# A change to a kernel

A Trainium2 kernel in raw Bass. Each change is traced through the code before it is run; then its result is given, and at the end why.

## The inputs

From the reference program:

~~~python
kernel_name = 'mk_decoder_preln_d1_seqx_r4_8e9115'
~~~

The reference program's inputs, by name, type and shape:

~~~text
x: float32 [2, 1024, 256]
ctx_1024: float32 [2, 77, 256]
L0_attn_Wc_down: float32 [256, 128]
L0_attn_Wq_up: float32 [128, 256]
L0_attn_Wkv_up: float32 [128, 32]
L0_attn_Wc_proj: float32 [256, 256]
L0_xattn_W_qkv: float32 [256, 768]
L0_xattn_b_qkv: float32 [768]
L0_xattn_W_out: float32 [256, 256]
L0_xattn_b_out: float32 [256]
L0_ffn_gate_w: float32 [14, 256]
L0_ffn_w1: float32 [14, 256, 512]
L0_ffn_b1: float32 [14, 512]
L0_ffn_w2: float32 [14, 512, 256]
L0_ffn_b2: float32 [14, 256]
~~~

## The kernel

This version passes the check below. Parts that the changes do not touch are left out, as marked.

~~~python
from contextlib import ExitStack
import concourse.bass as bass
from concourse import mybir
ALU = mybir.AluOpType
ACT = mybir.ActivationFunctionType
BF16 = mybir.dt.bfloat16
F16 = mybir.dt.float16
U32 = mybir.dt.uint32
I32 = mybir.dt.int32
F32 = mybir.dt.float32
AX_X = mybir.AxisListType.X
P = 128
EPS = 1e-5
CREDIT = 1
BIG = -1.0e30
UP = 64.0
SPLIT = 6
def decoder_layer(nc, x, ctx_in, w_down, w_qup, w_kvup, w_proj, w_qkv, b_qkv, w_out, b_out,
                  gate_w, w1, b1, w2, b2, out):
    B, T, D = x.shape
    S = ctx_in.shape[1]
    E, _, F = w1.shape
    HD = w_kvup.shape[1] // 2
    H = D // HD
    LAT = w_down.shape[1]
    C = D // P
    FC = F // P
    NT = T // P
    N = B * NT
    KQ = SPLIT * HD
    KM = KQ + 3
# ... lines 32 to 35 left out
    SP = 80
    NX = (2 * T * B + E * (P - 1)) // P
    NX += (NX + 1) % 2
    LEVELS = T * B // P
    WPE = C * F
    assert LAT == P and WPE == FC * D and KQ <= 96 and HG * P == 512 and S <= SP
    EARLY = 8
    ZERO = [(k, min(k + 2 * WPE // D, NX)) for k in range(0, NX, 2 * WPE // D)]
    with ExitStack() as stack:
        def sb(name, shape, dt=F32):
            return stack.enter_context(nc.sbuf_tensor(name, shape, dt))
        def sem(name):
            return stack.enter_context(nc.semaphore(name))
        ps = stack.enter_context(nc.psum_tensor("ps", [P, 8, 512], F32))
        def bank(k):
            return ps[:, k, :]
        X = sb("X", [P, N, D])
        WORDS = E * 2 * WPE
        BIGBUF = sb("BIGBUF", [P, WORDS])
        taken = [0]
        def place(shape, dt=F32, src=None):
            count = 1
            for k in shape:
                count *= k
            words = count // 2 if dt == BF16 else count
            flat = BIGBUF[:] if src is None else src[:].rearrange("p n d -> p (n d)")
            piece = flat[:, taken[0]:taken[0] + words]
            taken[0] += words
            assert taken[0] <= flat.shape[1]
            if dt == BF16:
                piece = piece.bitcast(BF16)
            axes = "abcde"[:len(shape)]
            if len(shape) == 1:
                return piece
            return piece.rearrange("p (%s) -> p %s" % (" ".join(axes), " ".join(axes)), **dict(zip(axes, shape)))
        QT = place([N, H, P], BF16)
        QF = place([NT, D + 2 * HD])
        QX = place([2, H, SPLIT, HD], BF16)
        qrest = place([H, HD])
        KX = place([NT, KQ + 16], BF16)
        KX2 = place([B, H, KQ + 16], BF16)[0:S]
        KV2 = place([B, 2 * D])[0:S]
# ... lines 78 to 82 left out
        wqkv = place([C, 3 * D])
        W16 = BIGBUF[:].bitcast(F16).rearrange("p (e m h x) -> p e m h x", e=E, m=2, h=2)
        XN = sb("XN", [P, NT, D])
        XT = sb("XT", [P, C, T])
# ... lines 87 to 90 left out
        STG = [sb("STG", [P, 2 * WPE])[:], XN[:].rearrange("p n d -> p (n d)")]
        XN3 = sb("XN3", [P, N, D])
        taken[0] = 0
        CX = place([B, D], src=XN3)[0:S]
        CT = place([B, C, S], src=XN3)
# ... lines 96 to 101 left out
        bqkv = sb("bqkv", [1, 3 * D])
        wout = sb("wout", [P, C, D])
        bout = sb("bout", [P, D])
        gateT = sb("gateT", [P, C, E])
        b1T = sb("b1T", [P, FC, E])
        ident = sb("ident", [P, P])
        identb = sb("identb", [P, P], BF16)
        mask_ts = sb("mask_ts", [P, P], BF16)
        mask_st = sb("mask_st", [P, P], BF16)
        before = sb("before", [P, P], BF16)
        onesb = sb("onesb", [P, P], BF16)
        ones1 = sb("ones1", [1, P])
        halfneg = sb("halfneg", [P, N])
        stats = sb("stats", [P, NT, 6])
# ... lines 116 to 122 stand in the diff
        MP = sb("MP", [P, 2, 3, H], BF16)
        MT = sb("MT", [3 * H, 2, P], BF16)
# ... lines 125 to 143 stand in the diff
        iotai = sb("iotai", [P, NX], I32)
        iotaf = sb("iotaf", [P, NX])
        cnt = sb("cnt", [P, E])
        tiles = sb("tiles", [P, E])
        earlier = sb("earlier", [P, E, E])
# ... lines 149 to 152 left out
        taken[0] = 0
# ... lines 154 to 163 left out
        HF = XT[:, 0, :].rearrange("p (a f) -> p a f", a=2)
        H16 = XT[:, 1, :].bitcast(F16).rearrange("p (a h f) -> p a h f", a=2, h=2)
        RET = BIGBUF[:, 0:2 * N * D].rearrange("p (k n d) -> p k n d", k=2, n=N)
# ... lines 167 to 176 stand in the diff
        nm_ready, mp_ready = sem("nm_ready"), sem("mp_ready")
        mrows = [sem("mrows_even"), sem("mrows_odd")]
        st_full, p_ready, pv_done = sem("st_full"), sem("p_ready"), sem("pv_done")
        yn_ready, yn_transposed, yt_ready = sem("yn_ready"), sem("yn_transposed"), sem("yt_ready")
        yf_ready, yf_turned = sem("yf_ready"), sem("yf_turned")
        proj_done, x1_ready = sem("proj_done"), sem("x1_ready")
        stored = sem("stored")
        s_small = sem("small_loaded")
        smallT, smallT_ready = sem("small_transposed"), sem("smallT_ready")
# ... lines 186 to 189 left out
        rt = {k: sem("r_" + k) for k in """var_ready rstd_ready xn_ready xn_transposed xt_ready lg_done lg_ready ex_ready
# ... lines 191 to 193 left out
        stg_loaded = [sem("stg_loaded_even"), sem("stg_loaded_odd")]
# ... lines 195 to 254 left out
            for p in range(len(pairs(items[n][1]))):
                pair_at[(n, p)] = len(pair_at)
# ... lines 257 to 264 stand in the diff
                sp.dma_start(CX[:, b, :], ctx_in[b]).then_inc(s["ctx_loaded"], 16)
            for n in range(N):
                sp.wait_ge(mt_ready, n + 1)
                b, i = items[n]
                for k in range(3):
                    sp.dma_start(QT[KQ + k:KQ + k + 1, b * NT + i, :, :],
                                 MT[k * H:(k + 1) * H, n % 2, :]).then_inc(mrows[n % 2], 16)
            sp.wait_ge(zeroed, 16 * len(ZERO))
            sp.wait_ge(v["xn_transposed"], CREDIT + N)
# ... lines 274 to 284 left out
            for first_expert, done, turns in ((EARLY + 2, 2, (E - EARLY - 2) // 2), (0, E - EARLY, EARLY // 2)):
                with sp.Fori(0, turns) as u:
                    for a in range(2):
                        sp.wait_ge(w["hi_ready"], CREDIT + u * 2 + max(done + a - 1, 0))
                        sp.wait_ge(w["lo_ready"], CREDIT + u * 2 + max(done + a - 1, 0))
                        expert = bass.ds(u * 2 + (first_expert + a), 1)
# ... lines 291 to 321 left out
        def _(pool):
            chain = [0]
            def link(ins):
                chain[0] += 1
                ins.then_inc(pool_chain, 1)
                pool.wait_ge(pool_chain, chain[0])
            def stepper(b, base, per):
                local = [0]
                def step(ins):
                    local[0] += 1
                    assert local[0] <= per
                    ins.then_inc(pool_chain, 1)
                    pool.wait_ge(pool_chain, b * per + (base + local[0]))
                return step
# ... lines 336 to 357 left out
            link(nc.gpsimd.affine_select(out=before[:], in_=before[:], compare_op=ALU.is_gt, fill=0.0, base=0,
                                         pattern=[[1, P]], channel_multiplier=-1))
            link(nc.gpsimd.memset(earlier[:], 1.0))
# ... lines 361 to 367 stand in the diff
                for q in (3, 5):
                    nc.gpsimd.tensor_copy(part[q], k)
                link(nc.gpsimd.tensor_copy(part[0], k))
                link(nc.gpsimd.tensor_tensor(krest2[:], k, part[0], ALU.subtract))
                nc.gpsimd.tensor_copy(part[4], krest2[:])
# ... lines 373 to 394 stand in the diff
                else:
                    pool.wait_ge(nm_ready, sum(chunks(i) == 2 for _, i in items[:n + 1]))
# ... lines 397 to 399 left out
                link(nc.gpsimd.tensor_copy(MP[:, n % 2, 0, :], m))
                link(nc.gpsimd.tensor_tensor(mrest[:], m, MP[:, n % 2, 0, :], ALU.subtract))
# ... lines 402 to 407 stand in the diff
                nc.gpsimd.tensor_tensor(rstd[:, :], ve[:, :], halfneg[:, 0:NT], ALU.pow).then_inc(v["rstd_ready"], 1)
                for i in range(NT):
                    q = QF[:, i, 0:D].rearrange("p (h d) -> p h d", h=H)
                    xq = QX[:, i % 2]
                    pool.wait_ge(v["qf_ready"], CREDIT + b * NT + (i + 1))
                    pool.wait_ge(v["qx_ready"], CREDIT + b * NT + i)
                    pool.wait_ge(v["qh_ready"], CREDIT + b * NT + (i + 1))
                    step(nc.gpsimd.tensor_tensor(qrest[:], q, xq[:, :, 0, :], ALU.subtract))
                    pool.wait_ge(v["qm_ready"], CREDIT + b * NT + (i + 1))
# ... lines 417 to 419 left out
            with pool.Fori(0, B) as b:
                step = stepper(b, chain[0], 2 * NT)
                for i in range(NT):
# ... lines 423 to 429 left out
                    nc.gpsimd.tensor_tensor(MP[:, i % 2, 2, :], mrest[:], MP[:, i % 2, 1, :],
                                            ALU.subtract).then_inc(v["mp_ready"], 1)
            chain[0] += B * 2 * NT
            pool.wait_ge(v["qt_ready"], CREDIT + N)
            for k in range(E - EARLY):
# ... lines 435 to 443 stand in the diff
                for k in range(2):
                    nc.gpsimd.indirect_dma_start(XS, bass.IndirectOffsetOnAxis(slot[:, k, n:n + 1], 0), XN3[:, n, :],
# ... lines 446 to 454 left out
        def _(act):
            def apart(a):
                nc.scalar.copy(scratch_act[:, a:a + 1], ones_act[:])
# ... lines 458 to 461 left out
                               .to_broadcast([P, H, 3, HD])).then_inc(sems["qh_ready"], 1)
# ... lines 463 to 473 left out
            for lo, hi in ZERO:
                act.dma_start(XS[lo * P:hi * P].rearrange("(n p) d -> p n d", p=P),
                              STG[0][:, 0:(hi - lo) * D].rearrange("p (n d) -> p n d", d=D)
                              ).then_inc(zeroed, 16)
            act.wait_ge(s["cx_transposed"], CREDIT + 1)
# ... lines 479 to 492 stand in the diff
                    act.wait_ge(s["lat_done"], CREDIT + b * 2)
                    nc.scalar.copy(XT[:, :, i * P:(i + 1) * P],
                                   bank(i % 2)[:, 0:C * P].rearrange("p (c t) -> p c t", c=C)).then_inc(s["xt_ready"], 1)
                    if i % 4 == 3:
# ... lines 497 to 499 left out
                        nc.scalar.copy(LT[:, g * 512:(g + 1) * 512], bank(2)).then_inc(s["lat_ready"], 1)
                for i in range(NT):
                    act.wait_ge(s["qkv_done"], CREDIT + b * NT + (i + 1))
                    act.wait_ge(s["qx_ready"], CREDIT + b * NT)
# ... lines 504 to 509 stand in the diff
                    if n >= 2:
                        act.wait_ge(mrows[n % 2], 48 * (n // 2))
                    r = ring_at[(kind, n, k)]
                    nc.scalar.copy(MT[:, n % 2, :], bank(4 + r % 2).bitcast(BF16)[0:3 * H, 0:P]).then_inc(mt_ready, 1)
# ... lines 514 to 520 left out
                elif kind == "ytr":
# ... lines 522 to 524 left out
                    nc.scalar.copy(YF[:, n % 2, :], bank(6 + n % 2)).then_inc(yf_ready, 1)
                elif kind == "yt":
                    act.wait_ge(yn_transposed, n + 1)
                    if n >= 2:
# ... lines 529 to 534 stand in the diff
                    act.wait_ge(v["q_done"], CREDIT + b * NT)
                    nc.scalar.copy(XT[:, :, i * P:(i + 1) * P],
                                   bank(i % 2)[:, 0:C * P].rearrange("p (c t) -> p c t", c=C)).then_inc(v["xt_ready"], 1)
                for i in range(NT):
                    act.wait_ge(v["q_done"], CREDIT + b * NT + (i + 1))
                    act.wait_ge(v["qx_ready"], CREDIT + b * NT)
                    nc.scalar.copy(QF[:, i, 0:D], bank(3 + i % 2)[:, 0:D]).then_inc(v["qf_ready"], 1)
# ... lines 542 to 547 left out
            for i in range(N + 3):
# ... lines 549 to 556 left out
                if 1 <= i <= N:
# ... lines 558 to 561 left out
                    nc.scalar.copy(YF[:, t % 2, :], bank(t % 4)).then_inc(v["yf_ready"], 1)
                if i >= 3:
                    t = i - 3
                    act.wait_ge(v["yn_transposed"], CREDIT + t + 1)
                    if t >= 2:
# ... lines 567 to 591 stand in the diff
                    act.wait_ge(e["up_done"], CREDIT + u * 2 + (c - 1))
                nc.scalar.activation(X16[:, c % 2, 0, :, :], bank(c % 2)[:, 0:D].rearrange("p (c t) -> p c t", c=C), ACT.Copy,
                                     scale=UP).then_inc(e["xh_ready"], 1)
# ... lines 595 to 619 left out
        def _(dve):
            chain = [0]
            def link(ins):
                chain[0] += 1
                ins.then_inc(dve_chain, 1)
                dve.wait_ge(dve_chain, chain[0])
            def apart():
                nc.vector.memset(scratch[:], 0.0)
            nc.vector.memset(ones_act[:], 1.0)
            nc.vector.memset(STG[0], 0.0).then_inc(zeros_ready, 1)
            def middle_parts(b, i, sems):
                dve.wait_ge(sems["qh_ready"], CREDIT + b * NT + (i + 1))
                nc.vector.tensor_tensor(QX[:, i % 2, :, 3:5, :],
# ... lines 633 to 639 stand in the diff
                def step(ins):
                    local[0] += 1
                    ins.then_inc(dve_chain, 1)
                    dve.wait_ge(dve_chain, b * LINKS + local[0])
# ... lines 644 to 650 left out
                nc.vector.tensor_scalar(ve[:, :], mv[:, :, 1], EPS, None, ALU.add).then_inc(s["var_ready"], 1)
# ... lines 652 to 657 left out
                for i in range(NT):
                    if i + 1 < NT:
                        middle_parts(b, i + 1, s)
                    if i == NT - 2:
# ... lines 662 to 671 left out
                        nc.vector.tensor_copy(VX[:, bass.ds(b * NT, NT), 0:HD], QF[:, :, D + HD:D + 2 * HD])
                        nc.vector.tensor_tensor(part[2], krest[:], part[1], ALU.subtract).then_inc(s["kx_ready"], 1)
                    dve.wait_ge(s["qx_transposed"], CREDIT + b * NT + (i + 1))
                    nc.vector.tensor_copy(QT[0:KQ, bass.ds(b * NT + i, 1), :, :],
# ... lines 676 to 681 stand in the diff
            for kind, n, k in order:
# ... lines 683 to 713 left out
            def stepper(b, base, per):
                local = [0]
                def step(ins):
                    local[0] += 1
                    assert local[0] <= per
                    ins.then_inc(dve_chain, 1)
                    dve.wait_ge(dve_chain, b * per + (base + local[0]))
                return step
            def norm(b, step, sems, before, to):
                if True:
                    for i in range(NT):
                        ins = nc.vector.bn_stats(stats[:, i, :], X[:, bass.ds(b * NT + i, 1), :])
                    step(ins)
                    apart()
                    for i in range(NT):
                        ins = nc.vector.bn_aggr(mv[:, i, :], stats[:, i, :])
                    step(ins)
                    nc.vector.tensor_scalar(ve[:, :], mv[:, :, 1], EPS, None, ALU.add).then_inc(sems["var_ready"], 1)
                    dve.wait_ge(sems["rstd_ready"], CREDIT + b + 1)
                    dve.wait_ge(before[0], CREDIT + before[1])
                    for i in range(NT):
                        nc.vector.tensor_scalar(to(b, i), X[:, bass.ds(b * NT + i, 1), :], mv[:, i, 0:1],
                                                rstd[:, i:i + 1], ALU.subtract, ALU.mult).then_inc(sems["xn_ready"], 1)
# ... lines 737 to 748 left out
            with dve.Fori(0, B) as b:
                for i in range(NT):
                    dve.wait_ge(v["smax_full"], CREDIT + b * NT + (i + 1))
                    dve.wait_ge(v["mp_ready"], CREDIT + b * NT + max(i - 1, 0))
                    nc.vector.tensor_reduce(nm[:, i % 2, 0:12].rearrange("p (a h) -> p a h", a=2),
                                            ps[:, 3 * (i % 2):3 * (i % 2) + 2, 0:6 * S].rearrange("p a (h s) -> p a h s", s=S),
# ... lines 755 to 760 stand in the diff
                if 2 <= i <= N + 1:
# ... lines 762 to 770 left out
                if i % 2 == 0 and 4 <= i < 4 + 2 * (E - EARLY):
                    k = (i - 4) // 2
                    dve.wait_ge(w["hi_ready"], CREDIT + k + 1)
                    nc.vector.scalar_tensor_tensor(out=W16[:, EARLY + k, :, 1, :], in0=STG[k % 2].rearrange("p (m x) -> p m x", m=2),
                                                   scalar=UP, in1=W16[:, EARLY + k, :, 0, :], op0=ALU.mult,
                                                   op1=ALU.subtract).then_inc(w["lo_ready"], 1)
                if i >= 4:
                    t = i - 4
# ... lines 779 to 831 stand in the diff
                                                scalar=float(P), in1=cnt[:].unsqueeze(2).to_broadcast([P, E, LEVELS]),
                                                op0=ALU.mult, op1=ALU.is_lt))
            link(nc.vector.tensor_reduce(tiles[:], levels, AX_X, ALU.add))
# ... lines 835 to 850 left out
            link(nc.vector.scalar_tensor_tensor(out=teh[:, 0:NX - 1], in0=tef[:, 1:NX], scalar=float(E), in1=tef[:, 0:NX - 1],
# ... lines 852 to 857 stand in the diff
                                               scalar=UP, in1=X16[:, c % 2, 0, :, :], op0=ALU.mult,
                                               op1=ALU.subtract).then_inc(e["xl_ready"], 1)
            def hidden(u, c):
                dve.wait_ge(e["hh_ready"], CREDIT + u * 2 + (c + 1))
                nc.vector.scalar_tensor_tensor(out=H16[:, c % 2, 1, :], in0=HF[:, c % 2, :], scalar=UP, in1=H16[:, c % 2, 0, :],
                                               op0=ALU.mult, op1=ALU.subtract).then_inc(e["hl_ready"], 1)
# ... lines 864 to 898 left out
        def _(pe):
            mm, tr = nc.tensor.matmul, nc.tensor.transpose
            pe.wait_ge(s["consts"], 1)
            pe.wait_ge(s["ctx_loaded"], 32)
            pe.wait_ge(s_small, 96)
            for b in range(B):
                for c in range(C):
                    tr(bank(0)[:, (b * C + c) * S:(b * C + c + 1) * S], CX[:, b, c * P:(c + 1) * P], ident[0:S, 0:S])
            for c in range(C):
                ins = tr(bank(1)[:, c * E:(c + 1) * E], gaterow[:, c * P:(c + 1) * P], ident[0:E, 0:E])
# ... lines 909 to 928 stand in the diff
                    pe.wait_ge(s["xt_ready"], CREDIT + b * NT + max(i - 1, 0))
                    for c in range(C):
                        ins = tr(bank(i % 2)[:, c * P:(c + 1) * P], XN[:, i, c * P:(c + 1) * P], ident[:])
                    ins.then_inc(s["xn_transposed"], 1)
                    if i % 4 == 3:
                        g = i // 4
                        pe.wait_ge(s["xt_ready"], CREDIT + b * NT + (i + 1))
# ... lines 936 to 939 left out
                for i in range(NT + 1):
# ... lines 941 to 945 left out
                    if i >= 1:
                        t = i - 1
                        pe.wait_ge(s["qx_ready"], CREDIT + b * NT + (t + 1))
# ... lines 949 to 954 left out
                pe.wait_ge(s["kt_ready"], CREDIT + b)
# ... lines 956 to 961 stand in the diff
            for kind, n, k in order:
# ... lines 963 to 1017 left out
                elif kind == "proj":
                    pe.wait_ge(yt_ready, n + 1)
                    for c in range(C):
                        ins = mm(bank(6 + n % 2)[:, D:2 * D], YT[:, n % 2, c, :], wproj[:, c, :], start=c == 0, stop=c == C - 1)
# ... lines 1022 to 1027 stand in the diff
                    pe.wait_ge(v["xt_ready"], CREDIT + b * NT + max(i - 1, 0))
                    for c in range(C):
                        ins = tr(bank(i % 2)[:, c * P:(c + 1) * P], XN[:, i, c * P:(c + 1) * P], ident[:])
                    ins.then_inc(v["xn_transposed"], 1)
                for i in range(NT + 1):
                    if i < NT:
                        pe.wait_ge(v["xt_ready"], CREDIT + b * NT + (i + 1))
                        pe.wait_ge(v["qh_ready"], CREDIT + b * NT + max(i - 1, 0))
# ... lines 1036 to 1069 left out
            for i in range(N + 4):
# ... lines 1071 to 1081 left out
                if 1 <= i <= N:
# ... lines 1083 to 1086 left out
                    for q in (2 * t, 2 * t + 1):
                        pe.wait_ge(v["p_ready"], CREDIT + q + 1)
                        for a in range(8):
                            h = (q % 2) * 8 + a
                            g, k = h % 4, h // 4
                            ins = mm(bank(t % 4)[32 * g:32 * g + 32, k * P:(k + 1) * P], V2X[:, b, h, :],
                                     PR[0:S, q % 3, a // 4, (a % 4) * P:(a % 4 + 1) * P], start=k == 0, stop=k == 3,
                                     skip_group_check=True)
# ... lines 1095 to 1107 left out
                if i >= 4:
                    t = i - 4
                    pe.wait_ge(v["yt_ready"], CREDIT + t + 1)
                    for c in range(C):
# ... lines 1112 to 1132 stand in the diff
            mm(bank(3)[:, 0:N * E], before[:], hotb[:].rearrange("p n e -> p (n e)"), start=False, stop=True,
               skip_group_check=True)
# ... lines 1135 to 1210 left out
~~~

## The check

Each version is built for the chip and then run in the instruction-level simulator with its race detector on. The run must end, and the outputs must be finite and agree with the reference within bounds. A version can fail by a data race, a semaphore race, a deadlock, NaN or inf, wrong values, a read of memory that it has not written, or a refusal by the build. The simulator fills memory that was never written with NaN and refuses most reads of bytes that still belong to an earlier tile. The race detector takes semaphore waits and drains, with what follows from them, as order. Queue order serves between TensorE's matmuls and transposes, except in the row-tile case below; on another engine it does not order a compute instruction's write after an earlier compute instruction's read, whatever the distance. It also counts as data races, when nothing orders them, two engines on one PSUM bank and 32-partition quadrant, reads included; two matmuls from different row tiles of one tiling mode into one bank and quadrant; and two Pool instructions in which different Q7 cores both read or both write the same 16 partitions, the cores being counted from each operand's start partition. A wait on an engine's compute instruction covers its earlier compute instructions. Most reads of SBUF or PSUM bytes last written under another tensor's name are refused, padding included.

## Change 1, to the kernel above

~~~diff
--- before.py
+++ after.py
@@ -116,7 +116,9 @@
         mv = sb("mv", [P, NT, 2])
         ve = sb("ve", [P, NT])
         rstd = sb("rstd", [P, NT])
-        KT2 = sb("KT2", [P, B, H, SP], BF16)
+        KTBUF = sb("KTBUF", [P, 1, B * H * SP // 2])
+        taken[0] = 0
+        KT2 = place([B, H, SP], BF16, src=KTBUF)
         nmx = sb("nmx", [P, 2, 2, H])
         nm = sb("nm", [P, 2, H])
         mrest = sb("mrest", [P, H])
@@ -125,19 +127,24 @@
         rinv = sb("rinv", [P, 2, H])
         YF = XT[:, 0, :].rearrange("p (a t) -> p a t", a=2)
         YT = sb("YT", [P, 2, C, P])
-        lg = sb("lg", [P, NT, E])
         scratch = sb("scratch", [P, 1])
         scratch_act = sb("scratch_act", [P, 2])
         ones_act = sb("ones_act", [P, 1])
         zerosH = sb("zerosH", [P, H])
-        top = sb("top", [P, NT, 8])
-        ex = sb("ex", [P, NT, E])
-        pr = sb("pr", [P, NT, E])
-        lmax = sb("lmax", [P, NT])
-        lsum = sb("lsum", [P, NT])
-        tix = sb("tix", [P, NT, 8], U32)
-        rank = sb("rank", [P, NT, 2])
-        wsum = sb("wsum", [P, NT])
+        stats3 = sb("stats3", [P, N, 6])
+        mv3 = sb("mv3", [P, N, 2])
+        ve3 = sb("ve3", [P, N])
+        rstd3 = sb("rstd3", [P, N])
+        lmax = sb("lmax", [P, N])
+        lsum = sb("lsum", [P, N])
+        tix = sb("tix", [P, N, 8], U32)
+        wsum = sb("wsum", [P, N])
+        taken[0] = 0
+        lg = place([N, E], src=KTBUF)
+        ex = place([N, E], src=KTBUF)
+        pr = place([N, E], src=KTBUF)
+        top = place([N, 8], src=KTBUF)
+        rank = place([N, 2], src=KTBUF)
         wts = sb("wts", [P, N, 2])
         hot = sb("hot", [P, 2, N, E])
         hotb = sb("hotb", [P, N, E], BF16)
@@ -167,10 +174,11 @@
         FINAL = BIGBUF[:, 2 * N * D:3 * N * D].rearrange("p (n d) -> p n d", n=N)
         XS = nc.dram_tensor("sorted_in", (NX * P, D), F32, kind="Internal").ap()
         YD = nc.dram_tensor("sorted_out", (NX * P, D), F32, kind="Internal").ap()
-        names = """x_loaded w_loaded ctx_loaded consts zeros_set var_ready rstd_ready xn_ready xn_transposed
+        names = """w_loaded ctx_loaded consts zeros_set var_ready rstd_ready xn_ready xn_transposed
             xt_ready lat_done lat_ready qkv_done qf_ready qh_ready qm_ready qx_ready qx_transposed qt_ready kx_ready kx_transposed kt_ready
             cx_transposed ct_ready kv2_done kv2_ready kx2_ready kx2_transposed kt2_ready""".split()
         s = {k: sem(k) for k in names}
+        x_loaded = [sem("x0_loaded"), sem("x1_loaded")]
         dve_chain, pool_chain = sem("dve_chain"), sem("pool_chain")
         smax_full, smax_free = sem("smax_full"), sem("smax_free")
         mt_ready = sem("mt_ready")
@@ -257,8 +265,8 @@
         block = stack.enter_context(nc.Block())
         @block.sync
         def _(sp):
-            sp.dma_start(X[:, 0:NT, :], x[0].rearrange("(n p) d -> p n d", p=P)).then_inc(s["x_loaded"], 16)
-            sp.dma_start(X[:, NT:N, :], x[1].rearrange("(n p) d -> p n d", p=P)).then_inc(s["x_loaded"], 16)
+            sp.dma_start(X[:, 0:NT, :], x[0].rearrange("(n p) d -> p n d", p=P)).then_inc(x_loaded[0], 16)
+            sp.dma_start(X[:, NT:N, :], x[1].rearrange("(n p) d -> p n d", p=P)).then_inc(x_loaded[1], 16)
             for q in credited:
                 sp.sem_inc(q, CREDIT)
             for b in range(B):
@@ -361,7 +369,23 @@
             link(nc.gpsimd.affine_select(out=earlier[:], in_=earlier[:], compare_op=ALU.is_gt, fill=0.0, base=0,
                                          pattern=[[1, E], [-1, E]], channel_multiplier=0))
             nc.gpsimd.tensor_copy(iotaf[:], iotai[:]).then_inc(s["consts"], 1)
-            for b in range(B):
+            base = chain[0]
+            with pool.Fori(0, B) as b:
+                pool.wait_ge(s["var_ready"], CREDIT + b + 1)
+                nc.gpsimd.tensor_tensor(rstd[:, :], ve[:, :], halfneg[:, 0:NT], ALU.pow).then_inc(s["rstd_ready"], 1)
+                step = stepper(b, base, NT)
+                for i in range(NT):
+                    q = QF[:, i, 0:D].rearrange("p (h d) -> p h d", h=H)
+                    xq = QX[:, i % 2]
+                    pool.wait_ge(s["qf_ready"], CREDIT + b * NT + (i + 1))
+                    pool.wait_ge(s["qx_ready"], CREDIT + b * NT + i)
+                    pool.wait_ge(s["qh_ready"], CREDIT + b * NT + (i + 1))
+                    step(nc.gpsimd.tensor_tensor(qrest[:], q, xq[:, :, 0, :], ALU.subtract))
+                    pool.wait_ge(s["qm_ready"], CREDIT + b * NT + (i + 1))
+                    nc.gpsimd.tensor_tensor(xq[:, :, 5, :], qrest[:], xq[:, :, 3, :],
+                                            ALU.subtract).then_inc(s["qx_ready"], 1)
+            chain[0] += B * NT
+            def context_parts(b):
                 pool.wait_ge(s["kv2_ready"], CREDIT + b + 1)
                 k = KV2[:, b, 0:D].rearrange("p (h d) -> p h d", h=H)
                 part = [KX2[:, b, :, q * HD:(q + 1) * HD] for q in range(SPLIT)]
@@ -373,22 +397,6 @@
                 link(nc.gpsimd.tensor_copy(part[1], krest2[:]))
                 nc.gpsimd.tensor_copy(V2X[:, b, :, 0:HD], KV2[:, b, D:2 * D].rearrange("p (h d) -> p h d", h=H))
                 nc.gpsimd.tensor_tensor(part[2], krest2[:], part[1], ALU.subtract).then_inc(s["kx2_ready"], 1)
-            base = chain[0]
-            with pool.Fori(0, B) as b:
-                pool.wait_ge(s["var_ready"], CREDIT + b + 1)
-                nc.gpsimd.tensor_tensor(rstd[:, :], ve[:, :], halfneg[:, 0:NT], ALU.pow).then_inc(s["rstd_ready"], 1)
-                step = stepper(b, base, NT)
-                for i in range(NT):
-                    q = QF[:, i, 0:D].rearrange("p (h d) -> p h d", h=H)
-                    xq = QX[:, i % 2]
-                    pool.wait_ge(s["qf_ready"], CREDIT + b * NT + (i + 1))
-                    pool.wait_ge(s["qx_ready"], CREDIT + b * NT + i)
-                    pool.wait_ge(s["qh_ready"], CREDIT + b * NT + (i + 1))
-                    step(nc.gpsimd.tensor_tensor(qrest[:], q, xq[:, :, 0, :], ALU.subtract))
-                    pool.wait_ge(s["qm_ready"], CREDIT + b * NT + (i + 1))
-                    nc.gpsimd.tensor_tensor(xq[:, :, 5, :], qrest[:], xq[:, :, 3, :],
-                                            ALU.subtract).then_inc(s["qx_ready"], 1)
-            chain[0] += B * NT
             for n in range(N):
                 if chunks(items[n][1]) == 1:
                     pool.wait_ge(smax_free, maxima_to(ring_at[("mt", n, 0)]))
@@ -402,6 +410,8 @@
                 link(nc.gpsimd.tensor_copy(MP[:, n % 2, 1, :], mrest[:]))
                 nc.gpsimd.tensor_tensor(MP[:, n % 2, 2, :], mrest[:], MP[:, n % 2, 1, :],
                                         ALU.subtract).then_inc(mp_ready, 1)
+                if n in (4, 6):
+                    context_parts((n - 4) // 2)
             with pool.Fori(0, B) as b:
                 step = stepper(b, chain[0], NT)
                 pool.wait_ge(v["var_ready"], CREDIT + b + 1)
@@ -435,9 +445,10 @@
                 pool.wait_ge(stg_loaded[k % 2], 32 * (k // 2 + 1))
                 nc.gpsimd.tensor_scalar(W16[:, EARLY + k, :, 0, :], STG[k % 2].rearrange("p (m x) -> p m x", m=2), UP, None,
                                         ALU.mult).then_inc(w["hi_ready"], 1)
-            with pool.Fori(0, B) as b:
+            for b in range(B):
+                row = slice(b * NT, (b + 1) * NT)
                 pool.wait_ge(rt["var_ready"], CREDIT + b + 1)
-                nc.gpsimd.tensor_tensor(rstd[:, :], ve[:, :], halfneg[:, 0:NT], ALU.pow).then_inc(rt["rstd_ready"], 1)
+                nc.gpsimd.tensor_tensor(rstd3[:, row], ve3[:, row], halfneg[:, 0:NT], ALU.pow).then_inc(rt["rstd_ready"], 1)
             pool.wait_ge(slot_ready, 1)
             pool.wait_ge(zeroed, 16 * len(ZERO))
             for n in range(N):
@@ -479,14 +490,6 @@
             nc.scalar.copy(CT[:], bank(0)[:, 0:B * C * S].rearrange("p (b c s) -> p b c s", b=B, c=C)).then_inc(s["ct_ready"], 1)
             nc.scalar.copy(gateT[:], bank(1)[:, 0:C * E].rearrange("p (c e) -> p c e", c=C)).then_inc(s["ct_ready"], 1)
             nc.scalar.copy(b1T[:], bank(1)[:, C * E:(C + FC) * E].rearrange("p (c e) -> p c e", c=FC)).then_inc(s["ct_ready"], 1)
-            for b in range(B):
-                act.wait_ge(s["kv2_done"], CREDIT + b + 1)
-                nc.scalar.copy(KV2[:, b, :], bank(2 + b)[0:S, :]).then_inc(s["kv2_ready"], 1)
-            for b in range(B):
-                act.wait_ge(s["kx2_transposed"], CREDIT + b + 1)
-                nc.scalar.copy(KT2[0:KM, b, :, 0:S].rearrange("p (a h) s -> p a h s", a=2),
-                               ps[:, 4 + 2 * b:6 + 2 * b, :].bitcast(BF16)[0:KM, :, 0:8 * SP].rearrange("p a (h s) -> p a h s", s=SP)[:, :, :, 0:S]
-                               ).then_inc(s["kt2_ready"], 1)
             with act.Fori(0, B) as b:
                 for i in range(NT):
                     act.wait_ge(s["xn_transposed"], CREDIT + b * NT + (i + 1))
@@ -504,6 +507,9 @@
                     act.wait_ge(s["kx_ready"], CREDIT + b)
                     nc.scalar.copy(QF[:, i, :], bank(3 + i % 2)[:, 0:D + 2 * HD]).then_inc(s["qf_ready"], 1)
                     first_parts(b, i, s)
+            for b in range(B):
+                act.wait_ge(s["kv2_done"], CREDIT + b + 1)
+                nc.scalar.copy(KV2[:, b, :], bank(b)[0:S, :]).then_inc(s["kv2_ready"], 1)
             for kind, n, k in order:
                 if kind == "mt":
                     act.wait_ge(smax_full, ring_at[(kind, n, k)] + 1)
@@ -529,6 +535,11 @@
                         act.wait_ge(proj_done, n - 1)
                     nc.scalar.copy(YT[:, n % 2, :, :],
                                    bank(6 + n % 2)[:, 0:D].rearrange("p (c t) -> p c t", c=C)).then_inc(yt_ready, 1)
+            for b in range(B):
+                act.wait_ge(s["kx2_transposed"], CREDIT + b + 1)
+                nc.scalar.copy(KT2[0:KM, b, :, 0:S].rearrange("p (a h) s -> p a h s", a=2),
+                               ps[:, 4 + 2 * b:6 + 2 * b, :].bitcast(BF16)[0:KM, :, 0:8 * SP].rearrange("p a (h s) -> p a h s", s=SP)[:, :, :, 0:S]
+                               ).then_inc(s["kt2_ready"], 1)
             with act.Fori(0, B) as b:
                 for i in range(NT):
                     act.wait_ge(v["xn_transposed"], CREDIT + b * NT + (i + 1))
@@ -567,25 +578,21 @@
                         act.wait_ge(v["proj_done"], CREDIT + t - 1)
                     nc.scalar.copy(YT[:, t % 2, :, :],
                                    bank(t % 4)[:, 0:D].rearrange("p (c t) -> p c t", c=C)).then_inc(v["yt_ready"], 1)
-            PER_ROW = EARLY // B
-            def high_parts(b, k0):
-                for k in (k0, k0 + 1):
-                    a = k % 2
-                    act.wait_ge(stg_loaded[a], b * (16 * PER_ROW) + 32 * ((E - EARLY + k) // 2 + 1))
+            for t in range(N):
+                act.wait_ge(rt["xn_transposed"], CREDIT + t + 1)
+                if t >= NT:
+                    act.wait_ge(rt["lg_done"], CREDIT + t - NT + 1)
+                nc.scalar.copy(XT[:, :, (t % NT) * P:(t % NT + 1) * P],
+                               bank(t % 2)[:, 0:C * P].rearrange("p (c t) -> p c t", c=C)).then_inc(rt["xt_ready"], 1)
+            act.wait_ge(rt["lg_ready"], CREDIT + 1)
+            nc.scalar.activation(ex[:], lg[:], ACT.Exp).then_inc(rt["ex_ready"], 1)
+            with act.Fori(0, EARLY // 2) as u:
+                for a in range(2):
+                    act.wait_ge(stg_loaded[a], u * 32 + 32 * ((E - EARLY) // 2 + 1))
                     apart(a)
-                    nc.scalar.activation(W16[:, bass.ds(b * PER_ROW + k, 1), :, 0, :].rearrange("p e m x -> p (e m) x"),
+                    nc.scalar.activation(W16[:, bass.ds(u * 2 + a, 1), :, 0, :].rearrange("p e m x -> p (e m) x"),
                                          STG[a].rearrange("p (m x) -> p m x", m=2), ACT.Copy,
                                          scale=UP).then_inc(w["hi_ready"], 1)
-            with act.Fori(0, B) as b:
-                act.wait_ge(rt["lg_done"], CREDIT + b)
-                for i in range(NT):
-                    act.wait_ge(rt["xn_transposed"], CREDIT + b * NT + (i + 1))
-                    nc.scalar.copy(XT[:, :, i * P:(i + 1) * P],
-                                   bank(i % 2)[:, 0:C * P].rearrange("p (c t) -> p c t", c=C)).then_inc(rt["xt_ready"], 1)
-                high_parts(b, 0)
-                act.wait_ge(rt["lg_ready"], CREDIT + b + 1)
-                nc.scalar.activation(ex[:], lg[:], ACT.Exp).then_inc(rt["ex_ready"], 1)
-                high_parts(b, 2)
             def turn(u, c):
                 act.wait_ge(e["xg_transposed"], CREDIT + u * 2 + (c + 1))
                 if not isinstance(u, int) or u * 2 + c >= 2:
@@ -633,7 +640,7 @@
                                         QF[:, i, 0:D].rearrange("p (h d) -> p h d", h=H).unsqueeze(2).to_broadcast([P, H, 2, HD]),
                                         QX[:, i % 2, :, 0:2, :], ALU.subtract).then_inc(sems["qm_ready"], 1)
             dve.wait_ge(s["consts"], 1)
-            dve.wait_ge(s["x_loaded"], 32)
+            dve.wait_ge(x_loaded[0], 16)
             LINKS = 5
             with dve.Fori(0, B) as b:
                 local = [0]
@@ -676,6 +683,7 @@
                                           ps[:, 6:8, :].bitcast(BF16)[0:KQ].rearrange("p a (h t) -> p (a h) t", t=P)
                                           ).then_inc(s["qt_ready"], 1)
                 assert local[0] == LINKS
+                dve.wait_ge(x_loaded[1], 16)
                 dve.wait_ge(s["kx_transposed"], CREDIT + b + 1)
                 nc.vector.tensor_copy(KT[0:KM, bass.ds(b, 1), :], bank(5).bitcast(BF16)[0:KM, :]).then_inc(s["kt_ready"], 1)
             chain[0] = B * LINKS
@@ -755,6 +763,12 @@
                                             AX_X, ALU.max, negate=True)
                     nc.vector.tensor_reduce(nm[:, i % 2, 12:16], bank(3 * (i % 2) + 2)[:, 0:4 * S].rearrange("p (h s) -> p h s", s=S),
                                             AX_X, ALU.max, negate=True).then_inc(v["smax_free"], 1)
+            def variances(b):
+                for t in range(b * NT, (b + 1) * NT):
+                    ins = nc.vector.bn_aggr(mv3[:, t, :], stats3[:, t, :])
+                link(ins)
+                row = slice(b * NT, (b + 1) * NT)
+                nc.vector.tensor_scalar(ve3[:, row], mv3[:, row, 1], EPS, None, ALU.add).then_inc(rt["var_ready"], 1)
             for i in range(N + 4):
                 if i < N:
                     nc.vector.tensor_tensor(X[:, i, :], X[:, i, :], bout[:], ALU.add)
@@ -779,53 +793,47 @@
                     dve.wait_ge(v["proj_done"], CREDIT + t + 1)
                     nc.vector.tensor_tensor(X[:, t, :], X[:, t, :], bank(t % 4)[:, D:2 * D],
                                             ALU.add).then_inc(v["x2_ready"], 1)
+                if i >= 5:
+                    t = i - 5
+                    dve.wait_ge(v["x2_ready"], CREDIT + t + 1)
+                    ins = nc.vector.bn_stats(stats3[:, t, :], X[:, t, :])
+                    if t == NT - 1:
+                        link(ins)
+                        variances(0)
             dve.wait_ge(v["x2_ready"], CREDIT + N)
-            PER_ROW = EARLY // B
-            def low_parts(b, k0):
-                for k in (k0, k0 + 1):
-                    dve.wait_ge(w["hi_ready"], CREDIT + b * PER_ROW + (E - EARLY + k + 1))
-                    expert = bass.ds(b * PER_ROW + k, 1)
-                    nc.vector.scalar_tensor_tensor(out=W16[:, expert, :, 1, :].rearrange("p e m x -> p (e m) x"),
-                                                   in0=STG[k % 2].rearrange("p (m x) -> p m x", m=2), scalar=UP,
-                                                   in1=W16[:, expert, :, 0, :].rearrange("p e m x -> p (e m) x"),
-                                                   op0=ALU.mult, op1=ALU.subtract).then_inc(w["lo_ready"], 1)
-            with dve.Fori(0, B) as b:
-                step = stepper(b, chain[0], 12)
-                norm(b, step, rt, (rt["xn_transposed"], b * NT), lambda b, i: XN3[:, bass.ds(b * NT + i, 1), :])
-                low_parts(b, 0)
-                dve.wait_ge(rt["lg_done"], CREDIT + b + 1)
-                l3 = bank(2)[:, 0:NT * E].rearrange("p (n e) -> p n e", e=E)
-                def wide(a):
-                    return a.unsqueeze(2).to_broadcast([P, NT, E])
-                step(nc.vector.tensor_reduce(lmax[:], l3, AX_X, ALU.max))
-                nc.vector.tensor_tensor(lg[:], l3, wide(lmax[:]), ALU.subtract).then_inc(rt["lg_ready"], 1)
-                dve.wait_ge(rt["ex_ready"], CREDIT + b + 1)
-                step(nc.vector.tensor_reduce(lsum[:], ex[:], AX_X, ALU.add))
-                step(nc.vector.reciprocal(lmax[:], lsum[:]))
-                step(nc.vector.tensor_tensor(pr[:], ex[:], wide(lmax[:]), ALU.mult))
-                apart()
-                for i in range(NT):
-                    ins = nc.vector.max(top[:, i, :], pr[:, i, :])
-                step(ins)
-                apart()
-                for i in range(NT):
-                    ins = nc.vector.max_index(tix[:, i, :], top[:, i, :], pr[:, i, :])
-                step(ins)
-                nc.vector.tensor_copy(rank[:], tix[:, :, 0:2])
-                step(nc.vector.tensor_tensor(wsum[:], top[:, :, 0], top[:, :, 1], ALU.add))
-                step(nc.vector.tensor_scalar(wsum[:], wsum[:], 1e-10, None, ALU.max))
-                step(nc.vector.reciprocal(lsum[:], wsum[:]))
-                tiles_b = bass.ds(b * NT, NT)
-                nc.vector.tensor_tensor(wts[:, tiles_b, :], top[:, :, 0:2], lsum[:].unsqueeze(2).to_broadcast([P, NT, 2]),
-                                        ALU.mult)
-                for k in range(2):
-                    ins = nc.vector.tensor_tensor(hot[:, k, tiles_b, :], iotaf[:, 0:E].unsqueeze(1).to_broadcast([P, NT, E]),
-                                                  wide(rank[:, :, k]), ALU.is_equal)
-                step(ins)
-                nc.vector.tensor_tensor(hotb[:, tiles_b, :], hot[:, 0, tiles_b, :], hot[:, 1, tiles_b, :],
-                                        ALU.add).then_inc(rt["hot_ready"], 1)
-                low_parts(b, 2)
-            chain[0] += B * 12
+            link(nc.vector.bn_stats(stats3[:, N - 1, :], X[:, N - 1, :]))
+            variances(1)
+            for t in range(N):
+                if t % NT == 0:
+                    dve.wait_ge(rt["rstd_ready"], CREDIT + t // NT + 1)
+                nc.vector.tensor_scalar(XN3[:, t, :], X[:, t, :], mv3[:, t, 0:1], rstd3[:, t:t + 1],
+                                        ALU.subtract, ALU.mult).then_inc(rt["xn_ready"], 1)
+            def wide(a):
+                return a.unsqueeze(2).to_broadcast([P, N, E])
+            l3 = bank(2)[:, 0:N * E].rearrange("p (n e) -> p n e", e=E)
+            dve.wait_ge(rt["lg_done"], CREDIT + N)
+            link(nc.vector.tensor_reduce(lmax[:], l3, AX_X, ALU.max))
+            nc.vector.tensor_tensor(lg[:], l3, wide(lmax[:]), ALU.subtract).then_inc(rt["lg_ready"], 1)
+            dve.wait_ge(rt["ex_ready"], CREDIT + 1)
+            link(nc.vector.tensor_reduce(lsum[:], ex[:], AX_X, ALU.add))
+            link(nc.vector.reciprocal(lmax[:], lsum[:]))
+            link(nc.vector.tensor_tensor(pr[:], ex[:], wide(lmax[:]), ALU.mult))
+            for t in range(N):
+                ins = nc.vector.max(top[:, t, :], pr[:, t, :])
+            link(ins)
+            for t in range(N):
+                ins = nc.vector.max_index(tix[:, t, :], top[:, t, :], pr[:, t, :])
+            link(ins)
+            nc.vector.tensor_copy(rank[:], tix[:, :, 0:2])
+            link(nc.vector.tensor_tensor(wsum[:], top[:, :, 0], top[:, :, 1], ALU.add))
+            link(nc.vector.tensor_scalar(wsum[:], wsum[:], 1e-10, None, ALU.max))
+            link(nc.vector.reciprocal(lsum[:], wsum[:]))
+            nc.vector.tensor_tensor(wts[:], top[:, :, 0:2], lsum[:].unsqueeze(2).to_broadcast([P, N, 2]), ALU.mult)
+            for k in range(2):
+                ins = nc.vector.tensor_tensor(hot[:, k], iotaf[:, 0:E].unsqueeze(1).to_broadcast([P, N, E]),
+                                              wide(rank[:, :, k]), ALU.is_equal)
+            link(ins)
+            nc.vector.tensor_tensor(hotb[:], hot[:, 0], hot[:, 1], ALU.add).then_inc(rt["hot_ready"], 1)
             dve.wait_ge(ranked, 1)
             link(nc.vector.tensor_copy(cnt[:], bank(4)[:, 0:E]))
             link(nc.vector.scalar_tensor_tensor(out=levels, in0=iotaf[:, 0:LEVELS].unsqueeze(1).to_broadcast([P, E, LEVELS]),
@@ -852,6 +860,14 @@
                                                 op0=ALU.mult, op1=ALU.add))
             nc.vector.scalar_tensor_tensor(out=TE3[:, 0:NX - 2], in0=tef[:, 2:NX], scalar=float(E * E), in1=teh[:, 0:NX - 2],
                                            op0=ALU.mult, op1=ALU.add).then_inc(te_ready, 1)
+            with dve.Fori(0, EARLY // 2) as u:
+                for a in range(2):
+                    dve.wait_ge(w["hi_ready"], CREDIT + u * 2 + (E - EARLY + a + 1))
+                    expert = bass.ds(u * 2 + a, 1)
+                    nc.vector.scalar_tensor_tensor(out=W16[:, expert, :, 1, :].rearrange("p e m x -> p (e m) x"),
+                                                   in0=STG[a].rearrange("p (m x) -> p m x", m=2), scalar=UP,
+                                                   in1=W16[:, expert, :, 0, :].rearrange("p e m x -> p (e m) x"),
+                                                   op0=ALU.mult, op1=ALU.subtract).then_inc(w["lo_ready"], 1)
             def turn(u, c):
                 dve.wait_ge(e["xh_ready"], CREDIT + u * 2 + (c + 1))
                 nc.vector.scalar_tensor_tensor(out=X16[:, c % 2, 1, :, :], in0=bank(c % 2)[:, 0:D].rearrange("p (c t) -> p c t", c=C),
@@ -909,20 +925,8 @@
             for c in range(FC):
                 ins = tr(bank(1)[:, (C + c) * E:(C + c + 1) * E], b1row[:, c * P:(c + 1) * P], ident[0:E, 0:E])
             ins.then_inc(s["cx_transposed"], 1)
+            pe.wait_ge(s["w_loaded"], 64)
             pe.wait_ge(s["ct_ready"], CREDIT + 3)
-            for b in range(B):
-                mm(bank(2 + b)[0:S, :], ones1[0:1, 0:S], bqkv[0:1, D:3 * D], start=True, stop=False)
-                for c in range(C):
-                    ins = mm(bank(2 + b)[0:S, :], CT[:, b, c, :], wqkv[:, c, D:3 * D], start=False, stop=c == C - 1)
-                ins.then_inc(s["kv2_done"], 1)
-            for b in range(B):
-                pe.wait_ge(s["kx2_ready"], CREDIT + b + 1)
-                for h in range(H):
-                    ins = tr(bank(4 + 2 * b + h // 8).bitcast(BF16)[0:KM, (h % 8) * SP:(h % 8) * SP + S],
-                             KX2[:, b, h, 0:KM], identb[0:S, 0:S])
-                ins.then_inc(s["kx2_transposed"], 1)
-            pe.wait_ge(s["w_loaded"], 64)
-            pe.wait_ge(s["kt2_ready"], CREDIT + B)
             with pe.Fori(0, B) as b:
                 for i in range(NT):
                     pe.wait_ge(s["xn_ready"], CREDIT + b * NT + (i + 1))
@@ -956,6 +960,12 @@
                 for i in range(NT):
                     ins = tr(bank(5).bitcast(BF16)[0:KM, i * P:(i + 1) * P], KX[:, i, 0:KM], identb[:])
                 ins.then_inc(s["kx_transposed"], 1)
+            for b in range(B):
+                mm(bank(b)[0:S, :], ones1[0:1, 0:S], bqkv[0:1, D:3 * D], start=True, stop=False)
+                for c in range(C):
+                    ins = mm(bank(b)[0:S, :], CT[:, b, c, :], wqkv[:, c, D:3 * D], start=False, stop=c == C - 1)
+                ins.then_inc(s["kv2_done"], 1)
+            pe.wait_ge(s["kv2_ready"], CREDIT + B)
             pe.wait_ge(s["qt_ready"], CREDIT + N)
             pe.wait_ge(s["kt_ready"], CREDIT + B)
             pe.wait_ge(s["qh_ready"], CREDIT + N)
@@ -1022,6 +1032,12 @@
                     ins.then_inc(proj_done, 1)
             pe.wait_ge(x1_ready, N)
             pe.wait_ge(p_ready, len(pair_at))
+            for b in range(B):
+                pe.wait_ge(s["kx2_ready"], CREDIT + b + 1)
+                for h in range(H):
+                    ins = tr(bank(4 + 2 * b + h // 8).bitcast(BF16)[0:KM, (h % 8) * SP:(h % 8) * SP + S],
+                             KX2[:, b, h, 0:KM], identb[0:S, 0:S])
+                ins.then_inc(s["kx2_transposed"], 1)
             with pe.Fori(0, B) as b:
                 for i in range(NT):
                     pe.wait_ge(v["xn_ready"], CREDIT + b * NT + (i + 1))
@@ -1112,21 +1128,22 @@
                         ins = mm(bank(t % 4)[:, D:2 * D], YT[:, t % 2, c, :], wout[:, c, :], start=c == 0, stop=c == C - 1)
                     ins.then_inc(v["proj_done"], 1)
             pe.wait_ge(v["x2_ready"], CREDIT + N)
-            for b in range(B):
-                for i in range(NT):
-                    pe.wait_ge(rt["xn_ready"], CREDIT + b * NT + (i + 1))
-                    pe.wait_ge(rt["xt_ready"], CREDIT + b * NT + max(i - 1, 0))
+            for i in range(N + 1):
+                if i < N:
+                    pe.wait_ge(rt["xn_ready"], CREDIT + i + 1)
+                    if i >= 2:
+                        pe.wait_ge(rt["xt_ready"], CREDIT + i - 1)
                     for c in range(C):
-                        ins = tr(bank(i % 2)[:, c * P:(c + 1) * P],
-                                 XN3[:, b * NT + i, c * P:(c + 1) * P], ident[:])
+                        ins = tr(bank(i % 2)[:, c * P:(c + 1) * P], XN3[:, i, c * P:(c + 1) * P], ident[:])
                     ins.then_inc(rt["xn_transposed"], 1)
-                for i in range(NT):
-                    pe.wait_ge(rt["xt_ready"], CREDIT + b * NT + (i + 1))
+                if i >= 1:
+                    t = i - 1
+                    pe.wait_ge(rt["xt_ready"], CREDIT + t + 1)
                     for c in range(C):
-                        ins = mm(bank(2)[:, i * E:(i + 1) * E], XT[:, c, i * P:(i + 1) * P], gateT[:, c, :],
-                                 start=i == 0 and c == 0, stop=c == C - 1, skip_group_check=True)
-                ins.then_inc(rt["lg_done"], 1)
-            pe.wait_ge(rt["hot_ready"], CREDIT + B)
+                        ins = mm(bank(2)[:, t * E:(t + 1) * E], XT[:, c, (t % NT) * P:(t % NT + 1) * P], gateT[:, c, :],
+                                 start=t == 0 and c == 0, stop=c == C - 1, skip_group_check=True)
+                    ins.then_inc(rt["lg_done"], 1)
+            pe.wait_ge(rt["hot_ready"], CREDIT + 1)
             for n in range(N - 1):
                 mm(bank(3)[:, (n + 1) * E:N * E].rearrange("p (n e) -> p n e", e=E), onesb[:],
                    hotb[:, n:n + 1, :].to_broadcast([P, N - 1 - n, E]), start=n == 0, stop=False, skip_group_check=True)
~~~

### Trace

1. The diff, hunk by hunk.
 - `KT2` becomes a piece of the new `KTBUF`; `lg`, `ex`, `pr`, `top`, `rank` are laid over it. `stats3`, `mv3`, `ve3`, `rstd3` are new; `lmax`, `lsum`, `tix`, `wsum` grow to N.
 - `x_loaded` splits into two semaphores, with SP and DVE following.
 - Pool: the context split becomes `context_parts`, called at n = 4 and 6; the routing rstd uses `ve3`/`rstd3`.
 - ACT: the `KV2` copies move after the first Fori (banks 0, 1); the `KT2` copies move after the `order` loop; routing runs over N tiles; early weights get their own loop.
 - DVE: `bn_stats` enters the N+4 loop; routing is one batch; early low parts follow `te_ready`.
 - PE: the context matmuls and transposes move; the `kt2_ready` wait goes; gate logits are pipelined.

2. Sizes. `YF[:, n % 2, :]` takes a whole bank, so T/2 = 512, T = 1024 and NT = 8. `bank(t % 4)[:, D:2 * D]` with `"p (a h)"` and 16 maxima gives H = 16 and D = 256, C = 2. B = 2, so N = 16. `BIGBUF` is E·2048 words; the inputs give E = 14, so it takes 112 KiB.

3. Does the overlay fit? `KTBUF` has 2·16·80/2 = 1280 words. lg, ex and pr take 3·224 = 672, top 128, rank 32: 832. The assert holds. Removed bytes exceed added bytes: lg/ex/pr alone free 1344, and the total falls.

4. Is `KT2` still live when `lg` is written? DVE writes `lg` after `dve.wait_ge(rt["lg_done"], CREDIT + N)`, a PE increment after all cross-attention matmuls. A wait covers earlier PE instructions, so those reads are over. All pieces belong to the tensor `KTBUF`, so no foreign name arises, and each of lg, ex, pr, top, rank is written before it is read.

5. X halves. Trip b = 0 normalises tiles 0–7 behind `x_loaded[0]` ≥ 16. `dve.wait_ge(x_loaded[1], 16)` stands at the end of trip 0, before tiles 8–15 are read in trip 1. Each semaphore gets one DMA only; no mixed completions.

6. PE context matmuls into banks 0 and 1. Does ACT still read those? At i = 7 of trip 1, PE waits `s["xt_ready"], CREDIT + b * NT + (i + 1)`, all 16 copies. The banks are free. ACT copies bank 0 while PE fills bank 1: separate banks. Then `pe.wait_ge(s["kv2_ready"], CREDIT + B)` holds the `order` loop. ACT reaches its copy once its Fori ends, and that Fori needs only PE work already issued. No cycle. `CT` in `XN3` is overwritten only by the routing norm, after v's `proj_done`.

7. Pool `context_parts`. `kv2_ready` comes before PE's `order` loop, so n = 4 does not block. `base = chain[0]` is taken before the Fori, `chain[0] += B * NT` follows, and later links count statically. Does the second call overwrite `krest2` while the first still reads it? The subtract with `kx2_ready` carries no link, but the n = 5 and 6 links wait on later Pool instructions and cover it. Where `krest2` lies is left out.

8. `KX2` transposes in banks 4–7. `pe.wait_ge(x1_ready, N)` and `p_ready` precede them, so the readers of banks 6/7 and 4/5 are finished. Now the next user: the v q-projection puts odd tiles in bank 4 (`bank(3 + i % 2)`). Could ACT still be copying bank 4 into `KT2`? PE waits `v["xt_ready"], CREDIT + b * NT + (i + 1)` first; ACT issues that after both `KT2` copies. Ordered. The same wait supplies the order lost with the `kt2_ready` wait, since the v scores follow it. `V2X` is written before the instruction carrying `kx2_ready`, which PE awaits.

9. DVE statistics. i = 5 takes t = 0, i = 12 takes t = 7 and runs `variances(0)`, i = 19 takes t = 14; t = 15 comes after the loop. Each waits `v["x2_ready"], CREDIT + t + 1`. The aggregates follow `link(ins)`, and the EPS add follows another link. Pool reads `ve3` after `var_ready` CREDIT+1 and CREDIT+2. Pool comes there after its 6 high parts, and DVE's low parts all come before its own wait: the low part k = 5 falls at i = 14, and DVE waits for `rstd_ready` only later. No cycle.

10. Gate logits. At i = 2 PE waits `xt_ready` CREDIT+1, so bank 0 is read out; at i = 15, CREDIT+14, tile 13 has left bank 1. ACT's tile 8 overwrites `XT` slot 0 after `lg_done` CREDIT+1. Bank 2 holds 16·14 = 224 columns; `start` is set only for t = 0, c = 0, so, as the Trainium skill's PSUM page states, later columns find cleared bits and overwrite, and c = 1 adds. DVE reads bank 2 after all 16. No two engines share it.

11. The batched softmax. `lmax` is read by the unlinked `lg` subtract and rewritten by `reciprocal(lmax[:], lsum[:])`; the linked `lsum` reduction between them covers it. `rank` is unlinked, but three links follow before `hot` reads it. `wts` reads `lsum` after a link. `lg_ready`, `ex_ready`, `hot_ready` now rise once, and the printed waits are CREDIT+1.

12. Early weights. SP loads expert 0 once hi and lo reach CREDIT+5; `stg_loaded[0]` then rises from 96 to 128, which equals ACT's u = 0 wait, 32·(3+1). u = 3 needs 224 = 7 loads. Could ACT's `hi_ready` stand in for Pool's sixth? ACT first waits `lg_ready`, which DVE issues after having seen hi = 6 for k = 5. So increments 7 to 14 are ACT's. DVE waits 7 … 14 in turn.

13. Does anything read `W16` early, now that low parts follow `te_ready`? The expert matmuls need `X16`, whose low half DVE writes in `turn`, after its low loop; that carries the order. A DVE wait before `te_ready` on SP work behind the expert loads would cycle, but no printed line has one.

14. Staging overlap. `STG[1]` is `XN`, and its loads for experts 1, 3, 5, 7 now run while DVE builds `levels`, `tef`, `teh`. Whether those are placed in `XN` is in the left-out lines 154 to 163. They cannot share BIGBUF words with early weights, since in the old order those weights were already stored when `levels` was written. `XT` would be harmless: its last reader is before `lg_done`. The place of the gathered tiles is also left out. This stays open.

15. Weighing. No printed line gives a fault. The riskiest printed access is PE's write of bank 4 in the v projection while ACT evacuates the `KX2` transposes; `pe.wait_ge(v["xt_ready"], CREDIT + b * NT + (i + 1))` closes it. The remaining doubt is a data race through the unseen placement in step 14. The forecast is a pass.

Verdict before the run: it passes the check (chance of passing: 66 in 100).

### Result

The version passed the check.

## Why change 1 passed

A near version failed with a data race:

~~~text
PsumBankConflict: PSUM bank conflict (core 0): PE WRITE(ps) and the earlier Activation READ(ps) both use PSUM bank 0, partitions 0-31, and nothing orders them: the earlier instruction is Activation instruction #17 and engine PE is only synchronized with Activation instructions through #0.
Prior Instruction I-1358 : ACT TensorCopy wait:S[cx_transposed]>=2 out=[dt.float32@XN3_set+512:[[4096, 128], [1, 308]]] in=[dt.float32@ps_set:[[4096, 128], [1, 308]]]  update:S[ct_ready]++1
[cut]
~~~

From that version to this one:

~~~diff
--- before.py
+++ after.py
@@ -927,4 +927,5 @@
             ins.then_inc(s["cx_transposed"], 1)
             pe.wait_ge(s["w_loaded"], 64)
+            pe.wait_ge(s["ct_ready"], CREDIT + 3)
             with pe.Fori(0, B) as b:
                 for i in range(NT):
@@ -960,5 +961,4 @@
                     ins = tr(bank(5).bitcast(BF16)[0:KM, i * P:(i + 1) * P], KX[:, i, 0:KM], identb[:])
                 ins.then_inc(s["kx_transposed"], 1)
-            pe.wait_ge(s["ct_ready"], CREDIT + 3)
             for b in range(B):
                 mm(bank(b)[0:S, :], ones1[0:1, 0:S], bqkv[0:1, D:3 * D], start=True, stop=False)
~~~

The easiest place to break was the start of PE's first `Fori`. PE transposes the context into `bank(0)` and the gate and b1 rows into `bank(1)`; ACT copies them out as `CT`, `gateT` and `b1T`, each raising `ct_ready`. The `Fori` then writes `bank(i % 2)`. For i = 0 and i = 1 its printed waits are `xn_ready`, raised by DVE, and `xt_ready` at `CREDIT`, which asks for no ACT copy. The change removes the context matmuls, the `KX2` transposes and the `kt2_ready` wait that stood between. What remains is `pe.wait_ge(s["ct_ready"], CREDIT + 3)` before the loop: all three copies must be done.

The near version had that wait after the `Fori`. Its message names an ACT read of bank 0 with 308 columns, written to `XN3_set+512`: the `CT` copy, placed after `CX`'s 2·256 words. PE was synchronized with ACT only through #0, the read being #17. The PE write is cut; it is likely the first `tr(bank(i % 2)...)`.

The rule comes from the check and the message: two engines on one PSUM bank and quadrant must be ordered. The Trainium skill's PSUM page says a real overlap raises an error and corrupts data. Bank 1, read for `gateT` and `b1T`, had the same exposure (not run).

On a chip. No chip run of this version is shown, and a pass in the simulator leaves that open.

The trace in hindsight. The forecast was right, but no step examined the first `Fori`'s writes to banks 0 and 1 against ACT's `CT`, `gateT` and `b1T` copies; the trace never mentions `ct_ready`. Step 6 treats only the later matmuls in those banks, and step 15 puts the main risk at bank 4.

Step 6 is false in "that Fori needs only PE work already issued": ACT also waits for Pool's `qx_ready` and DVE's `kx_ready`. The absence of a cycle stands by the result.

Step 14 is false in having the loads for experts 3, 5 and 7 run while DVE builds `levels`, `tef` and `teh`: from expert 2 on, SP waits for `lo_ready` at `CREDIT + 7` or more, which DVE raises only after the instruction that carries `te_ready`, so of the `STG[1]` loads only expert 1's can still be in flight then. Step 14 also rested on left-out placements; the pass settles for the simulator that the early staging loads race with nothing. The remaining counts in steps 3 and 7 to 12 agree with the code, given E = 14.

To carry over. When a change moves work from between one engine's PSUM evacuation and another engine's next write of that bank, check that a wait that covers the evacuation (on it or on a later compute instruction of that engine, for instance) still precedes the first new write, not merely the first use of the evacuated data.
